# A change to a kernel

A Trainium2 kernel in Tile for eight cores. Each change is traced through the code before it is run; then its result is given, and at the end why.

## The inputs

From the reference program:

~~~python
kernel_name = 'mk_prb_d2_jaxref_r4_36f51a'
~~~

The reference program's inputs, by name, type and shape, before any split over the cores:

~~~text
L0_attn_x: bfloat16 [1, 2048, 512]
L0_attn_wq: bfloat16 [512, 512]
L0_attn_wk: bfloat16 [512, 128]
L0_attn_wv: bfloat16 [512, 128]
L0_attn_wo: bfloat16 [512, 512]
L0_ffn_W_up: bfloat16 [2048, 512]
L0_ffn_W_gate: bfloat16 [2048, 512]
L0_ffn_W_down: bfloat16 [512, 2048]
L1_attn_Wq: bfloat16 [512, 512]
L1_attn_bq: bfloat16 [512]
L1_attn_Wk: bfloat16 [512, 512]
L1_attn_bk: bfloat16 [512]
L1_attn_Wv: bfloat16 [512, 512]
L1_attn_bv: bfloat16 [512]
L1_attn_Wg: bfloat16 [512, 512]
L1_attn_bg: bfloat16 [512]
L1_ffn_Wa: bfloat16 [512, 1536]
L1_ffn_Wp: bfloat16 [512, 512]
L1_ffn_w_std: bfloat16 [16]
L1_ffn_w_rec: bfloat16 [16]
~~~

## The kernel

This version passes the check below. Parts that the changes do not touch are left out, as marked.

~~~python
import math
import ml_dtypes
import numpy as np
import concourse.bass as bass
from concourse import mybir
from concourse.kernels.custom_comms.mesh import (
    tile_mesh_allgather_device,
    tile_mesh_alltoall_device,
)
F32 = mybir.dt.float32
BF = mybir.dt.bfloat16
FH = mybir.dt.float16
# ... lines 13 to 16 left out
GROUPS = [list(range(8))]
# ... lines 18 to 37 left out
def bc(ap, axis, n):
    a = ap.unsqueeze(axis)
    shape = list(a.shape)
    shape[axis] = n
    return a.to_broadcast(shape)
def kernel(tc, ins, outs):
    nc = tc.nc
    out = outs[0]
    x = ins["L0_attn_x"]
    V, S, P, T = nc.vector, nc.scalar, nc.gpsimd, nc.tensor
    eye = np.eye(128, dtype=np.float32)
    idx = np.arange(128)
    upper = (idx[:, None] <= idx[None, :]).astype(np.float32)
    freq = 10000.0 ** (-(np.arange(8, dtype=np.float32) * (2.0 / 16)))
    phase = np.arange(2048, dtype=np.float32)[:, None] * freq[None, :]
    low = np.concatenate([np.arange(64), np.arange(64)])
    mS, mT = np.where(upper.T > 0, 0.0, -1e30), np.where(upper > 0, 0.0, -1e30)
    c_bf = nc.inline_tensor(
        np.concatenate([eye[low], eye[low + 64], mS[low], mS[low + 64], mT[low], mT[low + 64], mS, mT,
                        np.ones((128, 128)), (idx[:, None] == 0) * np.ones((128, 128)), upper], 1).astype(ml_dtypes.bfloat16), name="c_bf")
    c_id = nc.inline_tensor(eye.astype(ml_dtypes.bfloat16), name="c_id")
    c_fh = nc.inline_tensor(eye.astype(np.float16), name="c_fh")
    rope_t = np.repeat(np.stack([np.cos(phase), np.sin(phase)], 1).astype(np.float32), 2, axis=2)
    rope_t = rope_t.reshape(16, 128, 32).transpose(1, 0, 2).reshape(128, 512)
    c_f32 = nc.inline_tensor(
        np.ascontiguousarray(np.concatenate([upper, np.ones((128, 128)), eye, rope_t], 1).astype(np.float32)), name="c_f32")
    from contextlib import ExitStack
    with ExitStack() as es:
        pool = lambda name, bufs: es.enter_context(tc.tile_pool(name=name, bufs=bufs))
        cp = pool("const", 1)
# ... lines 68 to 75 stand in the diff
        def mm():
            return pmm.tile([128, 512], F32, name="mm")
        def mmh(dt):
            return pmm.tile([128, 4, 128], dt, name="mm")
        cid = cp.tile([128, 128], BF, name="cid")
        cfh = cp.tile([128, 128], FH, name="cfh")
        cbf = cp.tile([128, 1408], BF, name="cbf")
# ... lines 83 to 116 stand in the diff
        nc.sync.dma_start(out=cfh[:], in_=c_fh[:, :])
        idb = cid[:]
        h_e0, h_e1, h_s0, h_s1, h_t0, h_t1, maskS, maskST, onesb, e0, m01 = (cbf[:, i * 128:(i + 1) * 128] for i in range(11))
        idh = cfh[:]
        tri, ones32, id32 = (cf[:, i * 128:(i + 1) * 128] for i in range(3))
        ropet = cf[:, 384:896].rearrange("p (t c f) -> p t c f", t=16, c=2)
        wl = [cp.tile([128, 512], BF, name=f"wl{i}") for i in range(2)]
        for i, nm in enumerate("qkvg"):
            nc.sync.dma_start(out=wl[i // 2][64 * (i % 2):64 * (i % 2) + 64, :], in_=ins["L1_attn_W" + nm][:, :])
        brow = cp.tile([128, 256], BF, name="brow")
        wa = ins["L1_ffn_Wa"].rearrange("(k p) n -> p k n", p=128)
        was = cp.tile([128, 4, 192], BF, name="was")
        for o, w, base_ in ((0, 48, 0), (48, 48, 384), (96, 64, 768), (160, 16, 1280), (176, 16, 1408)):
            nc.sync.dma_start(out=was[:, :, o:o + w], in_=wa[:, :, bass.ds(pid * w + base_, w)])
        wsr = cp.tile([128, 2, 2], BF, name="wsr")
        nc.sync.dma_start(out=wsr[:, 0, :], in_=ins["L1_ffn_w_std"][:].partition_broadcast(128))
        nc.sync.dma_start(out=wsr[:, 1, :], in_=ins["L1_ffn_w_rec"][:].partition_broadcast(128))
        wo = cp.tile([128, 4, 512], BF, name="wo")
        nc.sync.dma_start(out=wo[:], in_=ins["L0_attn_wo"].rearrange("(k p) n -> p k n", p=128))
        wp = cp.tile([128, 4, 512], BF, name="wp")
        nc.sync.dma_start(out=wp[:], in_=ins["L1_ffn_Wp"].rearrange("(k p) n -> p k n", p=128))
        qT0 = [None] * 4
        qT1 = [None] * 4
        kT0 = [cp.tile([128, 512], BF, name=f"kT0_{c}") for c in range(4)]
        v0 = [cp.tile([128, 4, 17], FH, name=f"v0_{c}") for c in range(4)]
        kT1 = [cp.tile([128, 2, 512], BF, name=f"kT1_{c}") for c in range(4)]
        v1 = [cp.tile([128, 4, 2, 33], FH, name=f"v1_{c}") for c in range(4)]
        den = cp.tile([128, 4, 2, 4, 2], F32, name="den")
        mode = {"exact": False}
        qa0 = [cp.tile([128, 4, 4, 64], BF, name=f"qa0_{c}") for c in range(2)] * 2
        ka0 = [cp.tile([128, 4, 2, 64], BF, name=f"ka0_{c}") for c in range(2)] * 2
        qa1 = [cp.tile([128, 4, 2, 128], BF, name=f"qa1_{c}") for c in range(2)] * 2
        ka1 = [cp.tile([128, 4, 2, 128], BF, name=f"ka1_{c}") for c in range(2)] * 2
        for c in range(2):
            P.memset(qa0[c][:], 0.0)
            P.memset(ka0[c][:], 0.0)
            P.memset(ka0[c][:, :, :, 48:49], 1.0)
            if c == 0:
                zer = cp.tile([128, 256], FH, name="zer")
                P.memset(zer[:], 0.0)
                for c_ in range(4):
                    P.memset(v0[c_][:, :, 16:17], 1.0)
        def late_memsets():
            P.memset(brow[:], 0.0)
            for i, nm in enumerate("qkvg"):
                nc.sync.dma_start(out=brow[0:1, 64 * i:64 * i + 64], in_=ins["L1_attn_b" + nm][:].unsqueeze(0))
            for c in range(2):
                P.memset(qa1[c][:], 0.0)
                P.memset(ka1[c][:], 0.0)
                P.memset(ka1[c][:, :, :, 96:97], 1.0)
            for c in range(4):
                P.memset(v1[c][:, :, :, 32:33], 1.0)
            for pc in (1, 2):
                z = 4 - slot(pc + 1)
                P.memset(osnd[pc][:, z:z + 4, :], 0.0)
                P.memset(snds[pc][:, z:z + 4, :], 0.0)
        I32 = mybir.dt.int32
        def ln_stats(src, nm, rs):
            n = len(src)
            st = p2.tile([128, 4, 6], F32, name="bnst")
            mv = p2.tile([128, 4, 2], F32, name="bnmv")
            for t in range(n):
                V.bn_stats(out=st[:, t, :], in_=src[t])
                V.bn_aggr(out=mv[:, t, :], in_=st[:, t, :])
            V.tensor_scalar(nm, mv[:, :n, 0], -1.0, None, ALU.mult)
            ve = p2.tile([128, 4], F32, name="ve")
            V.tensor_scalar(ve[:, :n], mv[:, :n, 1], EPS, None, ALU.add)
            yi = p2.tile([128, 4], I32, name="yi")
            yj = p2.tile([128, 4], I32, name="yj")
            V.tensor_single_scalar(yi[:, :n], ve[:, :n].bitcast(I32), 1, ALU.logical_shift_right)
            V.tensor_scalar(yj[:, :n], yi[:, :n], -1.0, float(0x5F3759DF), ALU.mult, ALU.add)
            y = yj[:, :n].bitcast(F32)
            ta = p2.tile([128, 4], F32, name="ta")
            yb = p2.tile([128, 4], F32, name="yb")
            for dst in (yb[:, :n], rs):
                V.tensor_tensor(ta[:, :n], y, y, ALU.mult)
                V.scalar_tensor_tensor(ta[:, :n], ta[:, :n], -0.5, ve[:, :n], ALU.mult, ALU.mult)
                V.scalar_tensor_tensor(dst, ta[:, :n], 1.5, y, ALU.add, ALU.mult)
# ... lines 195 to 198 left out
        def own_stats():
            ln_stats([xo[:, i, :] for i in range(2)], ost[:, 0:2], ost[:, 2:4])
            tile_mesh_allgather_device(tc, allst[:], ost[:], "R p f -> S p R f", replica_groups=GROUPS, stream="s")
# ... lines 202 to 208 left out
        def shift0(ch, sq, rs, qa):
            ns = p2.tile([128, 4, 5], F32, name="ns0")
            V.tensor_reduce(ns[:], sq[:].rearrange("p t (h d) -> p t h d", h=5), AX.X, ALU.add)
            r2 = p2.tile([128, 4], F32, name="r20")
            V.tensor_tensor(r2[:], rs, rs, ALU.mult)
            V.tensor_tensor(ns[:], ns[:], bc(r2[:], 2, 5), ALU.mult)
            km = p2.tile([128, 1], F32, name="km0")
# ... lines 216 to 218 left out
            kx = cp.tile([1, 1], F32, name=f"kx{ch}")
            V.reduce_max(kx[:], ps[0:1, 0:128], axis=AX.X)
            if ch:
                V.tensor_tensor(kx[:], kx[:], kmax[ch - 1][:], ALU.max)
            kmax[ch] = kx
            ps = mm()
            T.matmul(ps[:, 0:1], lhsT=ones32[0:1, :], rhs=kx[:], start=True, stop=True)
            kb = p2.tile([128, 1], F32, name="kb0")
            V.tensor_copy(kb[:], ps[:, 0:1])
            b2 = p2.tile([128, 4, 4], F32, name="b20")
            V.tensor_scalar(b2[:], ns[:, :, 0:4], kb[:, 0:1], None, ALU.mult)
            bi = p2.tile([128, 4, 4], I32, name="bi0")
            V.tensor_single_scalar(bi[:], b2[:].bitcast(I32), 1, ALU.logical_shift_right)
            bj = p2.tile([128, 4, 4], I32, name="bj0")
            V.tensor_scalar(bj[:], bi[:], float(0x1FBB4F2E), None, ALU.add)
            bb = bj[:].bitcast(F32)
            c1 = p2.tile([128, 4, 4], F32, name="c10")
# ... lines 236 to 242 stand in the diff
                if not mode["exact"]:
                    ln_stats([xc[:, t, :] for t in range(4)], nm, rs)
                    col_sums()
            else:
                s0, hi = (4 * ch) % 8, ch // 2
                nm, rs = allst[:, s0:s0 + 4, hi], allst[:, s0:s0 + 4, 2 + hi]
            qT0[ch] = cp.tile([128, 2, 512], BF, name=f"qT_{ch}")
            xT = p2.tile([128, 4, 512], BF, name="xT")
            for t in range(4):
                ps = mmh(BF)
                for k in range(4):
                    T.transpose(ps[:, k, :], xc[:, t, k * 128:(k + 1) * 128], idb)
                (S.copy if first else V.tensor_copy)(xT[:, :, t * 128:(t + 1) * 128], ps[:])
            ps = mm()
            for t in range(4):
                for k in range(4):
                    T.matmul(ps[:, t * 96:(t + 1) * 96], lhsT=xT[:, k, t * 128:(t + 1) * 128], rhs=wqkv[:, k, :], start=k == 0, stop=k == 3)
            qkv = p2.tile([128, 4, 96], F32, name="qkv")
            for t in range(4):
                V.scalar_tensor_tensor(qkv[:, t, :], csum[:], nm[:, t:t + 1], ps[:, t * 96:(t + 1) * 96], ALU.mult, ALU.add)
            qk = qkv[:, :, 0:80]
            sq = p1.tile([128, 4, 80], F32, name="sq0")
            if not mode["exact"]:
                if first:
                    S.activation(sq[:], qk, ACT.Square)
                else:
                    P.tensor_tensor(sq[:], qk, qk, ALU.mult)
            E = V
            rt = p2.tile([128, 4, 2, 16], F32, name="ropers")
            E.tensor_tensor(rt[:].rearrange("p t c f -> p t (c f)"), ropet[:, ch * 4:ch * 4 + 4].rearrange("p t c f -> p t (c f)"), bc(rs, 2, 32), ALU.mult)
            q5 = qk.rearrange("p t (h d) -> p t h d", h=5)
            t1 = p1.tile([128, 4, 80], F32, name="ropec")
            t2 = p1.tile([128, 4, 80], F32, name="ropes")
            V.tensor_tensor(t1[:].rearrange("p t (h d) -> p t h d", h=5), q5, bc(rt[:, :, 0, :], 2, 5), ALU.mult)
            E.tensor_tensor(t2[:].rearrange("p t (h d) -> p t h d", h=5), q5, bc(rt[:, :, 1, :], 2, 5), ALU.mult)
            rot = p2.tile([128, 4, 80], F32, name="rot")
            rv, c_, s_ = (a[:].rearrange("p t (f c) -> p t f c", c=2) for a in (rot, t1, t2))
            V.tensor_tensor(rv[:, :, :, 0], c_[:, :, :, 0], s_[:, :, :, 1], ALU.subtract)
            V.tensor_tensor(rv[:, :, :, 1], c_[:, :, :, 1], s_[:, :, :, 0], ALU.add)
            qa, ka = qa0[ch], ka0[ch]
            q4 = rot[:, :, 0:64].rearrange("p t (h d) -> p t h d", h=4)
            k4 = rot[:, :, 64:80]
            V.tensor_copy(ka[:, :, 0, 0:16], k4)
            V.tensor_tensor(ka[:, :, 0, 32:48], k4, ka[:, :, 0, 0:16], ALU.subtract)
            E.tensor_copy(ka[:, :, 0, 16:32], ka[:, :, 0, 0:16])
            V.tensor_copy(ka[:, :, 1, 0:48], ka[:, :, 0, 0:48])
            V.tensor_copy(qa[:, :, :, 0:16], q4)
            V.tensor_copy(qa[:, :, :, 32:48], qa[:, :, :, 0:16])
            V.tensor_tensor(qa[:, :, :, 16:32], q4, qa[:, :, :, 0:16], ALU.subtract)
            if mode["exact"]:
                V.memset(qa[:, :, :, 48:49], 0.0)
            else:
                shift0(ch, sq, rs, qa)
                if first:
                    V.memset(qa[:, 0, :, 48:49], 0.0)
            E.tensor_tensor(v0[ch][:, :, 0:16], qkv[:, :, 80:96], bc(rs, 2, 16), ALU.mult)
            for pr in range(2):
                ps = mmh(BF)
                for t in range(4):
                    T.transpose(ps[:, t, :], qa[:, t, 2 * pr:2 * pr + 2, :].rearrange("p h c -> p (h c)"), idb)
                (S.copy if first else V.tensor_copy)(qT0[ch][:, pr, :], ps[:].rearrange("p t r -> p (t r)"))
            ps = mmh(BF)
            for t in range(4):
                T.transpose(ps[:, t, :], ka[:, t].rearrange("p h c -> p (h c)"), idb)
            (S.copy if first else V.tensor_copy)(kT0[ch][:], ps[:].rearrange("p t r -> p (t r)"))
        def first_rows():
            qa = qa0[0]
            for r in range(2):
                rr = slice(r * 64, r * 64 + 64)
                ps = mm()
                for pr in range(2):
                    o = ps[:, pr * 128:pr * 128 + 128]
                    T.matmul(o, lhsT=qT0[0][rr, pr, 0:128], rhs=kT0[0][rr, 0:128], start=True, stop=False)
                    T.matmul(o, lhsT=h_e0[rr, :], rhs=h_s0[rr, :], start=False, stop=False)
                    T.matmul(o, lhsT=h_e1[rr, :], rhs=h_s1[rr, :], start=False, stop=True)
                qd = qa[:, 0].rearrange("p (a r) c -> p a r c", r=2)
                V.tensor_reduce(qd[:, :, r, 48:49], ps[:, 0:256].rearrange("p (a k) -> p a k", a=2), AX.X, ALU.max, negate=True)
            ps = mmh(BF)
# ... lines 321 to 326 stand in the diff
            else:
                heads, qT, kT, vv, qa, vw = 1, qT1, kT1, v1, qa1, 33
            rows = 128 // heads
            mcol = 48 if layer == 0 else 96
            nk = 4 * b + 4
            def kT_ap(r, c):
                return kT[c][r * rows:(r + 1) * rows, :] if layer == 0 else kT[c][:, slab, :]
            if not exact:
                qm = qT[b][:, slab, :]
            else:
                for ti in range(4):
                    for r in range(heads):
                        mp = p4.tile([128, 5], F32, name="mp")
                        n = 0
                        for c in range(b + 1):
                            w = 512 if c < b else 128 * (ti + 1)
                            ps = mm()
                            T.matmul(ps[:, :w], lhsT=qT[b][r * rows:(r + 1) * rows, slab, ti * 128:(ti + 1) * 128], rhs=kT_ap(r, c)[:, :w],
                                     start=True, stop=c < b)
                            if c == b and layer == 1:
                                T.matmul(ps[:, w - 128:w], lhsT=idb, rhs=maskS, start=False, stop=True)
                            if c == b and layer == 0:
                                rr = slice(r * 64, r * 64 + 64)
                                T.matmul(ps[:, w - 128:w], lhsT=h_e0[rr, :], rhs=h_s0[rr, :], start=False, stop=False)
                                T.matmul(ps[:, w - 128:w], lhsT=h_e1[rr, :], rhs=h_s1[rr, :], start=False, stop=True)
                            V.reduce_max(mp[:, n:n + 1], ps[:, :w], axis=AX.X)
# ... lines 353 to 358 stand in the diff
                    T.transpose(ps[:, t, :], src, idb)
                qmt = p2.tile([128, 512], BF, name="qm")
                V.tensor_copy(qmt[:], ps[:].rearrange("p t r -> p (t r)"))
                qm = qmt[:]
            pv = ppv.tile([128, 4, heads, vw], F32, name="pv")
# ... lines 364 to 369 left out
            if layer == 0:
                order = list(range(nk)) if exact or b else [1, 2, 3, 0]
                for j in order:
                    d = j - 4 * b
                    pe_mask = exact or j == 0
# ... lines 375 to 381 stand in the diff
                            T.matmul(st[:, r, c0:c0 + 128], lhsT=h_e0[rr, :], rhs=h_t0[rr, :], start=False, stop=False)
                            T.matmul(st[:, r, c0:c0 + 128], lhsT=h_e1[rr, :], rhs=h_t1[rr, :], start=False, stop=True)
                    p_ = pt_pool.tile([128, 2, 512], FH if exact else BF, name="pt")
                    S.activation(p_[:, :, c0:], st[:, :, c0:], ACT.Exp, scale=0.25)
                    if d >= 0 and not pe_mask:
# ... lines 387 to 392 stand in the diff
                    p_ = pt_pool.tile([128, 2, 512], FH, name="pt")
                    for jj in range(2):
# ... lines 395 to 401 stand in the diff
                    if j0 < 4 * b:
# ... lines 403 to 408 stand in the diff
                V.tensor_scalar(rec[:], pv[:, :, :, vw - 1:vw], 1e-30, None, ALU.max)
                V.reciprocal(rec[:], rec[:])
            else:
                V.reciprocal(rec[:], pv[:, :, :, vw - 1:vw])
            V.tensor_tensor(dst, pv[:, :, :, 0:vw - 1], rec[:].to_broadcast([128, 4, heads, vw - 1]), ALU.mult)
        ffn = {}
        PIECE = (0, 0, 1, 2)
        F8 = mybir.dt.float8e4
        def slot(ch):
# ... lines 418 to 424 stand in the diff
            V.memset(sums[:], 0.0)
            for i in range(3):
                junk = p2.tile([128, 1024], BF, name="tmp2k")
                S.activation(junk[:], wraw[:, i * 1024:(i + 1) * 1024], ACT.Abs, accum_out=sums[:, i:i + 1])
            tile_mesh_allgather_device(tc, allsums[:], sums[:], "R p f -> S p R f", replica_groups=GROUPS, stream="s")
        def ffn_weights():
            ps = mm()
            T.matmul(ps[:, 0:32], lhsT=ones32, rhs=allsums[:].rearrange("p r f -> p (r f)"), start=True, stop=True)
            sc = cp.tile([128, 4], F32, name="fsc")
            V.tensor_reduce(sc[:], ps[:, 0:32].rearrange("p (r f) -> p f r", r=8), AX.X, ALU.add)
            V.tensor_scalar(sc[:], sc[:], 1.0 / (2048 * 512), 1e-8, ALU.mult, ALU.add)
            th = cp.tile([128, 2, 4], F32, name="fth")
            V.tensor_scalar(th[:, 0, :], sc[:], 0.5, None, ALU.mult)
            V.tensor_scalar(th[:, 1, :], sc[:], -0.5, None, ALU.mult)
            osc = cp.tile([128, 1], F32, name="osc")
            V.tensor_tensor(osc[:], sc[:, 0:1], sc[:, 1:2], ALU.mult)
            V.tensor_tensor(osc[:], osc[:], sc[:, 2:3], ALU.mult)
            V.tensor_scalar(osc[:], osc[:], 0.5, None, ALU.mult)
            ffn["osc"] = osc
            ffn["hup"] = th[:, 0, 0:1]
            for i in range(3):
                neg = p2.tile([128, 1024], BF, name="tmp2k")
                q = cp.tile([128, 1024], BF, name=f"x1_{i}")
                wf = wraw[:, i * 1024:(i + 1) * 1024]
# ... lines 449 to 467 stand in the diff
                V.tensor_scalar(xn[:], xo[:, i, :], ost[:, i:i + 1], ost[:, 2 + i:3 + i], ALU.add, ALU.mult)
                ps = mmh(FH)
# ... lines 470 to 496 stand in the diff
        def prep1():
            for i in range(2):
                ps = mmh(BF)
                for k in range(4):
# ... lines 501 to 526 stand in the diff
            of = o_rcv[:].rearrange("p r c -> p (r c)")
            for k in range(4):
                T.transpose(ps[:, k, :], of[:, k * 128:(k + 1) * 128], idh)
            oT = p2.tile([128, 4, 128], FH, name="oT")
            V.tensor_copy(oT[:], ps[:])
            acc = mm()
            for k in range(4):
                T.matmul(acc[:], lhsT=oT[:, k, :], rhs=wo[:, k, :], start=k == 0, stop=k == 3)
            x1[pc] = cp.tile([128, 512], F32, name=f"x1_{pc}")
            V.tensor_tensor(x1[pc][:], base[:, 1 if pc else 0, :], acc[:], ALU.add)
            st = p2.tile([128, 2], F32, name="midst")
            ln_stats([x1[pc][:]], st[:, 0:1], st[:, 1:2])
            xn = p2.tile([128, 512], FH, name="xn")
            V.tensor_scalar(xn[:], x1[pc][:], st[:, 0:1], st[:, 1:2], ALU.add, ALU.mult)
            ps = mmh(FH)
            for k in range(4):
# ... lines 543 to 557 stand in the diff
                for k in range(4):
                    T.matmul(ps[:, 0:448], lhsT=every[:, R, k * 128:(k + 1) * 128], rhs=w1[:, k, :], start=k == 0, stop=False)
                T.matmul(ps[:, 0:256], lhsT=e0, rhs=brow[:], start=False, stop=True)
                (V.tensor_copy if ch < 2 else S.copy)(pr[:, t, :], ps[:, 0:448])
# ... lines 562 to 568 stand in the diff
            for t in range(4):
                first = kv_state["n"] == 0
                T.matmul(cum[:, t * 64:(t + 1) * 64], lhsT=tri, rhs=kv[:, t, :], start=True, stop=first)
# ... lines 572 to 594 stand in the diff
                    ps = mmh(BF)
                    for t in range(4):
                        T.transpose(ps[:, t, :], src[:, t, h, :], idb)
                    (V.tensor_copy if ch < 2 else S.copy)(dst[:, h, :], ps[:].rearrange("p t r -> p (t r)"))
        def tail(pc, rcv):
            ps = mmh(FH)
            for k in range(4):
                T.transpose(ps[:, k, :], rcv[:, 1, 2 * k:2 * k + 2, :].rearrange("p r c -> p (r c)"), idh)
            yT = p2.tile([128, 4, 128], FH, name="oT")
            V.tensor_copy(yT[:], ps[:])
            acc = mm()
# ... lines 606 to 616 stand in the diff
        orcv = [None] * 3
        snds = [cp.tile([128, 8, 128], FH, name=f"snd{pc}") for pc in range(3)]
        rcvs = [None] * 3
# ... lines 620 to 637 stand in the diff
            dall = cp.tile([128, 8], F32, name="dall")
            tile_mesh_allgather_device(tc, dall[:], dmin[:], "R p f -> S p (R f)", replica_groups=GROUPS, stream="s")
            V.tensor_reduce(dmin[:], dall[:], AX.X, ALU.min)
            ps = mm()
# ... lines 642 to 646 left out
            V.tensor_copy(fl[:], dfl[:, 1:2])
            return nc.values_load(fl[0:1, 0:1], min_val=0, max_val=1)
        def run(exact):
            mode["exact"] = exact
# ... lines 651 to 695 stand in the diff
            run(True)
~~~

## The check

Each version is built for the chip and then run in the instruction-level simulator with its race detector on. The run must end, and the outputs must be finite and agree with the reference within bounds. A version can fail by a data race, a semaphore race, a deadlock, NaN or inf, wrong values, a read of memory that it has not written, or a refusal by the build. The simulator fills memory that was never written with NaN and refuses most reads of bytes that still belong to an earlier tile. Tile gives a tile its slot at its first write; tiles of one tag take their slots in the order in which the code first writes them, while other ready work may be reordered; a deadlock over slots is found when the kernel is built.

## Change 1, to the kernel above

~~~diff
--- before.py
+++ after.py
@@ -68,8 +68,8 @@
         p1 = pool("work1", 1)
         p2 = pool("work2", 2)
         p4 = pool("work4", 4)
-        p8 = pool("big", 5)
-        pt_pool = pool("pt", 7)
+        p16 = pool("big", 3)
+        pt_pool = pool("pt", 6)
         pst = es.enter_context(tc.psum_pool(name="pst", bufs=2))
         pmm = es.enter_context(tc.psum_pool(name="pmm", bufs=3))
         ppv = es.enter_context(tc.psum_pool(name="ppv", bufs=1))
@@ -83,34 +83,34 @@
         cf = cp.tile([128, 896], F32, name="cf")
         wqkv = cp.tile([128, 4, 96], BF, name="wqkv")
         xs = {}
-        def load_x(c2, halves):
-            t = p8.tile([128, 8, 512], BF, name="big8")
-            xr = x[0, c2 * 1024:(c2 + 1) * 1024, :].rearrange("(t p) d -> p t d", p=128)
-            for h in range(halves):
-                w = 8 // halves
-                nc.sync.dma_start(out=t[:, w * h:w * h + w], in_=xr[:, w * h:w * h + w])
-            xs[c2] = t
+        def big(shape, dt):
+            t = p16.tile([128, 8192], dt, name="big16")
+            n = int(np.prod(shape))
+            v = t[:, 0:n]
+            names = "abc"[:len(shape)]
+            return v.rearrange("p (" + " ".join(names) + ") -> p " + " ".join(names), **dict(zip(names, shape)))
+        def load_x(parts):
+            if 0 in parts:
+                xs[0] = big((16, 512), BF)
+            for a, b in ((0, 2), (2, 4), (4, 8), (8, 12), (12, 16)):
+                if a in parts:
+                    nc.sync.dma_start(out=xs[0][:, a:b], in_=x[0, a * 128:b * 128, :].rearrange("(t p) d -> p t d", p=128))
         S.dma_start(out=cid[:], in_=c_id[:, :])
         S.dma_start(out=wqkv[:, :, 0:64], in_=ins["L0_attn_wq"].rearrange("(k p) n -> p k n", p=128))
         S.dma_start(out=wqkv[:, :, 64:80], in_=ins["L0_attn_wk"].rearrange("(k p) n -> p k n", p=128))
         S.dma_start(out=wqkv[:, :, 80:96], in_=ins["L0_attn_wv"].rearrange("(k p) n -> p k n", p=128))
-        xs0 = p8.tile([128, 8, 512], BF, name="big8")
-        xs[0] = xs0
-        xr = x[0, 0:1024, :].rearrange("(t p) d -> p t d", p=128)
-        for h in range(2):
-            nc.sync.dma_start(out=xs0[:, 2 * h:2 * h + 2], in_=xr[:, 2 * h:2 * h + 2])
+        load_x((0, 2))
         nc.sync.dma_start(out=cbf[:], in_=c_bf[:, :])
         S.dma_start(out=cf[:], in_=c_f32[:, :])
         pid = nc.sync.partition_id()
         xo = cp.tile([128, 2, 512], BF, name="xo")
         for i in range(2):
             nc.sync.dma_start(out=xo[:, i, :], in_=x[0, bass.ds(pid * 128 + 1024 * i, 128), :])
-        wraw = p8.tile([128, 3072], BF, name="big8")
+        wraw = cp.tile([128, 3072], BF, name="wraw")
         wup = wraw[:, 0:1024].rearrange("p (a b) -> p a b", a=2)
         wgt = wraw[:, 1024:2048].rearrange("p (a b) -> p a b", a=2)
         wdn = wraw[:, 2048:3072].rearrange("p (a b) -> p a b", a=4)
-        nc.sync.dma_start(out=xs0[:, 4:8], in_=xr[:, 4:8])
-        load_x(1, 2)
+        load_x((4, 8, 12))
         nc.sync.dma_start(out=wup, in_=ins["L0_ffn_W_up"].rearrange("(e p) d -> p e d", p=128))
         nc.sync.dma_start(out=wgt, in_=ins["L0_ffn_W_gate"].rearrange("(e p) d -> p e d", p=128))
         nc.sync.dma_start(out=wdn, in_=ins["L0_ffn_W_down"].rearrange("(k p) e -> p k e", p=128))
@@ -236,7 +236,7 @@
             V.tensor_scalar(c1[:], bb, -1.04, 320.0, ALU.mult, ALU.add)
             V.scalar_tensor_tensor(qa[:, :, :, 48], bb, -0.2, c1[:], ALU.mult, ALU.min)
         def front0(ch):
-            xc = xs[ch // 2][:, 4 * (ch % 2):4 * (ch % 2) + 4, :]
+            xc = xs[0][:, 4 * ch:4 * ch + 4, :]
             first = ch == 0
             if first:
                 nm, rs = st0[:, 0:4], st0[:, 4:8]
@@ -321,6 +321,7 @@
             for pr in range(2):
                 T.transpose(ps[:, pr, :], qa[:, 0, 2 * pr:2 * pr + 2, :].rearrange("p h c -> p (h c)"), idb)
             V.tensor_copy(qT0[0][:, :, 0:128], ps[:, 0:2, :])
+        anchor = {}
         def attn(layer, b, slab, dst, exact=True):
             if layer == 0:
                 heads, qT, kT, vv, qa, vw = 2, qT0, kT0, v0, qa0, 17
@@ -353,6 +354,7 @@
                             n += 1
                         qs = qa[b][:, ti, 2 * slab + r, :] if layer == 0 else qa[b][:, ti, slab, :]
                         V.tensor_reduce(qs[:, mcol:mcol + 1], mp[:, :n], AX.X, ALU.max, negate=True)
+                    yield
                 ps = mmh(BF)
                 for t in range(4):
                     src = qa[b][:, t, 2 * slab:2 * slab + 2, :].rearrange("p h c -> p (h c)") if layer == 0 else qa[b][:, t, slab, :]
@@ -375,7 +377,7 @@
                     c0 = 128 * d if d > 0 else 0
                     st = pst.tile([128, 2, 512], F32, name="st")
                     for r in range(2):
-                        T.matmul(st[:, r, c0:], lhsT=kT_ap(r, j // 4)[:, (j % 4) * 128:(j % 4) * 128 + 128], rhs=qm[r * 64:(r + 1) * 64, c0:], start=True, stop=d < 0 or not pe_mask)
+                        anchor["pe"] = T.matmul(st[:, r, c0:], lhsT=kT_ap(r, j // 4)[:, (j % 4) * 128:(j % 4) * 128 + 128], rhs=qm[r * 64:(r + 1) * 64, c0:], start=True, stop=d < 0 or not pe_mask)
                     if d >= 0 and pe_mask:
                         for r in range(2):
                             rr = slice(r * 64, r * 64 + 64)
@@ -387,6 +389,7 @@
                         V.tensor_tensor(p_[:, :, c0:c0 + 128], p_[:, :, c0:c0 + 128], bc(m01, 1, 2), ALU.mult)
                     for r in range(2):
                         pv_add(j, r, p_[:, r, :], order)
+                    yield
             else:
                 for j0 in range(0, nk, 2):
                     st = pst.tile([128, 2, 512], F32, name="st")
@@ -395,7 +398,7 @@
                         j = j0 + jj
                         d = j - 4 * b
                         c0 = 128 * d if d > 0 else 0
-                        T.matmul(st[:, jj, c0:], lhsT=kT_ap(0, j // 4)[:, (j % 4) * 128:(j % 4) * 128 + 128], rhs=qm[:, c0:], start=True, stop=d < 0)
+                        anchor["pe"] = T.matmul(st[:, jj, c0:], lhsT=kT_ap(0, j // 4)[:, (j % 4) * 128:(j % 4) * 128 + 128], rhs=qm[:, c0:], start=True, stop=d < 0)
                         if d >= 0:
                             T.matmul(st[:, jj, c0:c0 + 128], lhsT=idb, rhs=maskST, start=False, stop=True)
                             S.activation(p_[:, jj, c0:], st[:, jj, c0:], ACT.Exp)
@@ -403,6 +406,7 @@
                         S.activation(p_[:], st[:], ACT.Exp)
                     for jj in range(2):
                         pv_add(j0 + jj, 0, p_[:, jj, :], list(range(nk)))
+                    yield
             rec = p2.tile([128, 4, heads, 1], F32, name=f"rec{layer}")
             if not exact:
                 V.tensor_copy(den[:, b, slab].unsqueeze(3), pv[:, :, :, vw - 1:vw])
@@ -418,7 +422,6 @@
             return (0, 4, 0, 4)[ch]
         allsums = cp.tile([128, 8, 4], F32, name="fsums")
         wq8 = {}
-        wm = cp.tile([128, 6, 512], BF, name="wm")
         base = cp.tile([128, 2, 512], F32, name="base")
         def ffn_sums():
             sums = cp.tile([128, 4], F32, name="fsum")
@@ -449,19 +452,24 @@
                 V.tensor_scalar(neg[:], wf, th[:, 1, i:i + 1], None, ALU.is_lt)
                 V.scalar_tensor_tensor(q[:], wf, th[:, 0, i:i + 1], neg[:], ALU.is_gt, ALU.subtract)
                 ffn[i] = q
-            n = 0
-            for i, e in ((0, 0), (1, 0), (0, 1), (1, 1), (2, 0), (2, 1)):
-                ps = mmh(BF)
-                for k in range(4):
-                    c = e * 512 + k * 128 if i < 2 else k * 256 + e * 128
-                    T.transpose(ps[:, k, :], ffn[i][:, c:c + 128], idb)
-                m_ = wm[:, n, :]
-                n += 1
-                V.tensor_copy(m_, ps[:].rearrange("p k c -> p (k c)"))
-                w8 = p8.tile([128, 8, 512], BF, name="big8")
-                tile_mesh_allgather_device(tc, w8[:], m_, "R p f -> S p R f", replica_groups=GROUPS, stream="w")
-                wq8[i, e] = w8
-        def ffn_rows():
+            wm = cp.tile([128, 3, 1024], BF, name="wraw")
+            for i in range(3):
+                for e in range(2):
+                    ps = mmh(BF)
+                    for k in range(4):
+                        c = e * 512 + k * 128 if i < 2 else k * 256 + e * 128
+                        T.transpose(ps[:, k, :], ffn[i][:, c:c + 128], idb)
+                    V.tensor_copy(wm[:, i, e * 512:(e + 1) * 512], ps[:].rearrange("p k c -> p (k c)"))
+            for i in range(3):
+                wq8[i] = big((8, 1024), BF)
+            with tc.collective(replica_groups=GROUPS, shared_outs=[wq8[0], wq8[1]], sems=1, stream="w") as cc:
+                (recv,) = cc.sems
+                inc = 0
+                for i in range(2):
+                    inc += cc.remote_dma_broadcast_einops(wq8[i], wm[:, i, :], remote_sem=recv, repeat="R p f -> S p R f")
+                cc.wait_inc(recv, inc, acquire=[wq8[0], wq8[1]])
+            tile_mesh_allgather_device(tc, wq8[2], wm[:, 2, :], "R p f -> S p R f", replica_groups=GROUPS, stream="w")
+        def ffn_up():
             xnT = cp.tile([128, 4, 256], FH, name="xnT")
             for i in range(2):
                 xn = p2.tile([128, 512], FH, name="xn")
@@ -470,27 +478,30 @@
                 for k in range(4):
                     T.transpose(ps[:, k, :], xn[:, k * 128:(k + 1) * 128], idh)
                 V.tensor_copy(xnT[:, :, i * 128:(i + 1) * 128], ps[:])
-            hid = cp.tile([128, 2, 8, 256], BF, name="hid")
+            hid = p1.tile([128, 4096], BF, name="pr1")[:].rearrange("p (e r c) -> p e r c", e=2, r=8)
+            ffn["hid"] = hid
             for e in range(2):
                 for R in range(0, 8, 2):
                     up = mm()
                     for r in range(2):
                         for k in range(4):
-                            T.matmul(up[:, r * 256:(r + 1) * 256], lhsT=wq8[0, e][:, R + r, k * 128:(k + 1) * 128], rhs=xnT[:, k, :], start=k == 0, stop=k == 3)
+                            T.matmul(up[:, r * 256:(r + 1) * 256], lhsT=wq8[0][:, R + r, e * 512 + k * 128:e * 512 + (k + 1) * 128], rhs=xnT[:, k, :], start=k == 0, stop=k == 3)
                     th = p1.tile([128, 512], F32, name="ftanh")
                     S.activation(th[:], up[:], ACT.Tanh, scale=ffn["hup"])
-                    sl = p2.tile([128, 512], F32, name="fsl")
+                    sl = p2.tile([128, 512], F32, name="tmp2k")
                     V.scalar_tensor_tensor(sl[:], th[:], 1.0, up[:], ALU.add, ALU.mult)
                     gt = mm()
                     for r in range(2):
                         for k in range(4):
-                            T.matmul(gt[:, r * 256:(r + 1) * 256], lhsT=wq8[1, e][:, R + r, k * 128:(k + 1) * 128], rhs=xnT[:, k, :], start=k == 0, stop=k == 3)
+                            T.matmul(gt[:, r * 256:(r + 1) * 256], lhsT=wq8[1][:, R + r, e * 512 + k * 128:e * 512 + (k + 1) * 128], rhs=xnT[:, k, :], start=k == 0, stop=k == 3)
                     V.tensor_tensor(hid[:, e, R:R + 2].rearrange("p e r -> p (e r)"), sl[:], gt[:], ALU.mult)
+                    yield
+        def ffn_down():
             for i in range(2):
                 dn = mm()
                 for e in range(2):
                     for R in range(8):
-                        T.matmul(dn[:], lhsT=hid[:, e, R, i * 128:(i + 1) * 128], rhs=wq8[2, e][:, R, :], start=R + e == 0, stop=R + e == 8)
+                        T.matmul(dn[:], lhsT=ffn["hid"][:, e, R, i * 128:(i + 1) * 128], rhs=wq8[2][:, R, e * 512:(e + 1) * 512], start=R + e == 0, stop=R + e == 8)
                 V.scalar_tensor_tensor(base[:, i, :], dn[:], ffn["osc"][:, 0:1], xo[:, i, :], ALU.mult, ALU.add)
         w1 = cp.tile([128, 4, 448], BF, name="w1")
         cs1 = cp.tile([128, 2, 32], F32, name="cs1")
@@ -501,26 +512,26 @@
                     T.transpose(ps[:, k, :], wl[i][:, k * 128:(k + 1) * 128], idb)
                 V.tensor_copy(w1[:, :, i * 128:(i + 1) * 128], ps[:])
             ra = cp.tile([128, 2, 2], F32, name="ra")
-            P.tensor_scalar(ra[:, 0, :], wsr[:, 1, :], 0.1, None, ALU.is_gt)
-            P.tensor_scalar(ra[:, 1, :], ra[:, 0, :], -1.0, 1.0, ALU.mult, ALU.add)
+            V.tensor_scalar(ra[:, 0, :], wsr[:, 1, :], 0.1, None, ALU.is_gt)
+            V.tensor_scalar(ra[:, 1, :], ra[:, 0, :], -1.0, 1.0, ALU.mult, ALU.add)
             sq = cp.tile([128, 2, 2], F32, name="sq1")
-            P.tensor_scalar(sq[:], wsr[:], 1e-8, None, ALU.max)
+            V.tensor_scalar(sq[:], wsr[:], 1e-8, None, ALU.max)
             for h in range(2):
                 ql = was[:, :, 160 + 8 * h:168 + 8 * h]
                 kl = was[:, :, 176 + 8 * h:184 + 8 * h]
-                P.tensor_copy(w1[:, :, 256 + 32 * h:280 + 32 * h], was[:, :, 24 * h:24 * h + 24])
-                P.tensor_copy(w1[:, :, 320 + 32 * h:344 + 32 * h], was[:, :, 48 + 24 * h:72 + 24 * h])
+                V.tensor_copy(w1[:, :, 256 + 32 * h:280 + 32 * h], was[:, :, 24 * h:24 * h + 24])
+                V.tensor_copy(w1[:, :, 320 + 32 * h:344 + 32 * h], was[:, :, 48 + 24 * h:72 + 24 * h])
                 t = p1.tile([128, 4, 4, 8], F32, name="seltmp")
-                P.tensor_scalar(t[:, 0], kl, ra[:, 0, h:h + 1], None, ALU.mult)
-                P.tensor_scalar(t[:, 1], ql, ra[:, 1, h:h + 1], None, ALU.mult)
-                P.tensor_scalar(t[:, 2], ql, ra[:, 0, h:h + 1], None, ALU.mult)
-                P.tensor_scalar(t[:, 3], kl, ra[:, 1, h:h + 1], None, ALU.mult)
-                P.tensor_tensor(w1[:, :, 280 + 32 * h:288 + 32 * h], t[:, 0], t[:, 1], ALU.add)
-                P.tensor_tensor(w1[:, :, 344 + 32 * h:352 + 32 * h], t[:, 2], t[:, 3], ALU.add)
+                V.tensor_scalar(t[:, 0], kl, ra[:, 0, h:h + 1], None, ALU.mult)
+                V.tensor_scalar(t[:, 1], ql, ra[:, 1, h:h + 1], None, ALU.mult)
+                V.tensor_scalar(t[:, 2], ql, ra[:, 0, h:h + 1], None, ALU.mult)
+                V.tensor_scalar(t[:, 3], kl, ra[:, 1, h:h + 1], None, ALU.mult)
+                V.tensor_tensor(w1[:, :, 280 + 32 * h:288 + 32 * h], t[:, 0], t[:, 1], ALU.add)
+                V.tensor_tensor(w1[:, :, 344 + 32 * h:352 + 32 * h], t[:, 2], t[:, 3], ALU.add)
                 isq = 1.0 / math.sqrt(32.0)
                 for (o, a, w) in ((0, 0, 24), (24, 1, 8)):
-                    P.tensor_scalar(cs1[:, h, o:o + w], sq[:, a, h:h + 1].to_broadcast([128, w]), isq, None, ALU.mult)
-            P.tensor_copy(w1[:, :, 384:448], was[:, :, 96:160])
+                    V.tensor_scalar(cs1[:, h, o:o + w], sq[:, a, h:h + 1].to_broadcast([128, w]), isq, None, ALU.mult)
+            V.tensor_copy(w1[:, :, 384:448], was[:, :, 96:160])
         x1 = {}
         def mid(pc, o_rcv):
             ps = mmh(FH)
@@ -543,15 +554,15 @@
                 T.transpose(ps[:, k, :], xn[:, k * 128:(k + 1) * 128], idh)
             mine = p2.tile([128, 512], FH, name="xn1mine")
             V.tensor_copy(mine[:], ps[:].rearrange("p k r -> p (k r)"))
-            every = p8.tile([128, 8, 512], FH, name="big8")
-            tile_mesh_allgather_device(tc, every[:], mine[:], "R p f -> S p R f", replica_groups=GROUPS, stream="a")
+            every = big((8, 512), FH)
+            tile_mesh_allgather_device(tc, every, mine[:], "R p f -> S p R f", replica_groups=GROUPS, stream="a")
             return every
         kvacc = cp.tile([128, 64], F32, name="kvacc")
         kv_state = {"n": 0}
         def front1(ch, every):
             snd = snds[PIECE[ch]]
             qT1[ch] = cp.tile([128, 2, 512], BF, name=f"qT_{ch}")
-            pr = p8.tile([128, 4, 448], F32, name="big8")
+            pr = p1.tile([128, 2048], F32, name="pr1")[:, 0:1792].rearrange("p (t c) -> p t c", t=4)
             for t in range(4):
                 R = slot(ch) + t
                 ps = mm()
@@ -562,7 +573,7 @@
             th = p2.tile([128, 4, 64], F32, name="gth")
             S.activation(th[:], pr[:, :, 192:256], ACT.Tanh, scale=0.5)
             kv = p2.tile([128, 4, 64], F32, name="kv")
-            P.tensor_tensor(kv[:], pr[:, :, 64:128], pr[:, :, 128:192], ALU.mult)
+            V.tensor_tensor(kv[:], pr[:, :, 64:128], pr[:, :, 128:192], ALU.mult)
             u = p2.tile([128, 4, 64], F32, name="gu")
             V.scalar_tensor_tensor(u[:], th[:], 1.0, pr[:, :, 0:64], ALU.add, ALU.mult)
             cum = mm()
@@ -572,23 +583,23 @@
                 if not first:
                     T.matmul(cum[:, t * 64:(t + 1) * 64], lhsT=ones32, rhs=kvacc[:], start=False, stop=True)
                 if first:
-                    P.tensor_copy(kvacc[:], kv[:, t, :])
+                    V.tensor_copy(kvacc[:], kv[:, t, :])
                 else:
-                    P.tensor_tensor(kvacc[:], kvacc[:], kv[:, t, :], ALU.add)
+                    V.tensor_tensor(kvacc[:], kvacc[:], kv[:, t, :], ALU.add)
                 kv_state["n"] += 1
             s0 = slot(ch)
             V.scalar_tensor_tensor(snd[:, s0:s0 + 4, 0:64], cum[:, 0:256].rearrange("p (t c) -> p t c", t=4), 0.5, u[:], ALU.mult, ALU.mult)
-            P.tensor_copy(v1[ch][:, :, :, 0:32], pr[:, :, 384:448].rearrange("p t (h d) -> p t h d", h=2))
+            V.tensor_copy(v1[ch][:, :, :, 0:32], pr[:, :, 384:448].rearrange("p t (h d) -> p t h d", h=2))
             qs = p2.tile([128, 4, 2, 32], F32, name="qs1")
             V.tensor_tensor(qs[:], pr[:, :, 256:320].rearrange("p t (h d) -> p t h d", h=2), bc(cs1[:], 1, 4), ALU.mult)
             qa, ka = qa1[ch], ka1[ch]
             q, k = qs[:], pr[:, :, 320:384].rearrange("p t (h d) -> p t h d", h=2)
             V.memset(qa[:, :, :, 96:97], 0.0)
             V.tensor_copy(qa[:, :, :, 0:32], q)
-            P.tensor_copy(qa[:, :, :, 64:96], qa[:, :, :, 0:32])
+            V.tensor_copy(qa[:, :, :, 64:96], qa[:, :, :, 0:32])
             V.tensor_tensor(qa[:, :, :, 32:64], q, qa[:, :, :, 0:32], ALU.subtract)
             V.tensor_copy(ka[:, :, :, 0:32], k)
-            P.tensor_copy(ka[:, :, :, 32:64], ka[:, :, :, 0:32])
+            V.tensor_copy(ka[:, :, :, 32:64], ka[:, :, :, 0:32])
             V.tensor_tensor(ka[:, :, :, 64:96], k, ka[:, :, :, 0:32], ALU.subtract)
             for src, dst in ((qa, qT1[ch]), (ka, kT1[ch])):
                 for h in range(2):
@@ -606,11 +617,11 @@
             for k in range(4):
                 T.matmul(acc[:], lhsT=yT[:, k, :], rhs=wp[:, k, :], start=k == 0, stop=k == 3)
             res = p2.tile([128, 8, 64], F32, name="tmp2k")
-            P.tensor_tensor(res[:], x1[pc][:].rearrange("p (r c) -> p r c", r=8), rcv[:, 0], ALU.add)
+            V.tensor_tensor(res[:], x1[pc][:].rearrange("p (r c) -> p r c", r=8), rcv[:, 0], ALU.add)
             fo = p2.tile([128, 512], BF, name="xn1mine")
             V.tensor_tensor(fo[:], res[:].rearrange("p r c -> p (r c)"), acc[:], ALU.add)
-            fin = p8.tile([128, 8, 512], BF, name="big8")
-            tile_mesh_allgather_device(tc, fin[:], fo[:], "R p f -> S p R f", replica_groups=GROUPS, stream="a")
+            fin = big((8, 512), BF)
+            tile_mesh_allgather_device(tc, fin, fo[:], "R p f -> S p R f", replica_groups=GROUPS, stream="a")
             r0, n, s0 = ((0, 8, 0), (1024, 4, 0), (1536, 4, 4))[pc]
             nc.sync.dma_start(out=out[0, r0:r0 + 128 * n, :].rearrange("(r p) d -> p r d", p=128), in_=fin[:, s0:s0 + n, :])
         osnd = [cp.tile([128, 8, 64], FH, name=f"osnd{pc}") for pc in range(3)]
@@ -620,18 +631,23 @@
         def l0_attn(ch):
             s0 = slot(ch)
             for pr in range(2):
-                attn(0, ch, pr, osnd[PIECE[ch]][:, s0:s0 + 4, 32 * pr:32 * pr + 32].rearrange("p t (h d) -> p t h d", h=2), exact=mode["exact"])
+                yield from attn(0, ch, pr, osnd[PIECE[ch]][:, s0:s0 + 4, 32 * pr:32 * pr + 32].rearrange("p t (h d) -> p t h d", h=2), exact=mode["exact"])
         def l0_exchange(pc):
             orcv[pc] = p2.tile([128, 8, 64], FH, name="orcv")
             tile_mesh_alltoall_device(tc, orcv[pc][:], osnd[pc][:], replica_groups=GROUPS, stream="a")
         def l1_attn(ch):
             s0 = slot(ch)
             for h in range(2):
-                attn(1, ch, h, snds[PIECE[ch]][:, s0:s0 + 4, 64 + 32 * h:96 + 32 * h].unsqueeze(2))
+                yield from attn(1, ch, h, snds[PIECE[ch]][:, s0:s0 + 4, 64 + 32 * h:96 + 32 * h].unsqueeze(2))
         def l1_out(pc):
             rcvs[pc] = p2.tile([128, 2, 8, 64], FH, name="rcv")
             tile_mesh_alltoall_device(tc, rcvs[pc][:], snds[pc][:], "R p S (a c) -> S p a R c", sizes={"a": 2}, replica_groups=GROUPS, stream="a")
-            tail(pc, rcvs[pc])
+        def adv(g, n=1000):
+            for _ in range(n):
+                if next(g, g) is g:
+                    break
+        def behind():
+            return tc.issue_after(anchor["pe"].ins)
         def flag_of():
             dmin = cp.tile([128, 1], F32, name="dmin")
             V.tensor_reduce(dmin[:], den[:].rearrange("p a b c d -> p (a b c d)"), AX.X, ALU.min)
@@ -651,45 +667,77 @@
             kv_state["n"] = 0
             fast = not exact
             if exact:
-                load_x(0, 2)
-                load_x(1, 2)
+                load_x((0, 2, 4, 8, 12))
             front0(0)
             if fast:
                 first_rows()
                 own_stats()
                 late_memsets()
-            l0_attn(0)
+            a0, a1, a2, a3 = (l0_attn(c) for c in range(4))
+            b0, b1, b2, b3 = (l1_attn(c) for c in range(4))
+            adv(a0)
+            front0(1)
             if fast:
                 ffn_sums()
-            front0(1)
+            adv(a1, 2)
+            front0(2)
             if fast:
-                ffn_weights()
-            front0(2)
-            l0_attn(1)
+                with behind():
+                    ffn_weights()
+            adv(a1)
             l0_exchange(0)
+            front0(3)
+            adv(a2, 4)
             if fast:
-                ffn_rows()
                 prep1()
-            ev0 = mid(0, orcv[0])
-            front0(3)
-            l0_attn(2)
+                up = ffn_up()
+                for _ in range(8):
+                    adv(a2, 2)
+                    with behind():
+                        adv(up, 1)
+                adv(up)
+            adv(a2)
             l0_exchange(1)
-            front1(0, ev0)
-            front1(1, ev0)
-            ev1 = mid(1, orcv[1])
-            l0_attn(3)
+            adv(a3, 2)
+            if fast:
+                with behind():
+                    ffn_down()
+            adv(a3, 2)
+            with behind():
+                ev0 = mid(0, orcv[0])
+            adv(a3, 4)
+            with behind():
+                ev1 = mid(1, orcv[1])
+            adv(a3, 4)
+            with behind():
+                front1(0, ev0)
+            adv(a3, 6)
+            with behind():
+                front1(1, ev0)
+            adv(a3, 8)
+            with behind():
+                front1(2, ev1)
+            adv(a3)
             l0_exchange(2)
-            l1_attn(0)
-            front1(2, ev1)
-            ev2 = mid(2, orcv[2])
-            l1_attn(1)
+            adv(b0)
+            with behind():
+                ev2 = mid(2, orcv[2])
+            adv(b1)
             l1_out(0)
-            front1(3, ev2)
-            l1_attn(2)
+            adv(b2, 8)
+            with behind():
+                front1(3, ev2)
+            adv(b2)
+            with behind():
+                tail(0, rcvs[0])
             l1_out(1)
             flag = flag_of() if fast else None
-            l1_attn(3)
+            adv(b3, 11)
+            with behind():
+                tail(1, rcvs[1])
+            adv(b3)
             l1_out(2)
+            tail(2, rcvs[2])
             return flag
         flag = run(False)
         with tc.If(flag > 0):
~~~

### Trace

1. The hunks in order.
 - Pools: `big` goes from 5 slots to 3 slots of [128,8192] 2-byte (16 KiB); `pt` 7 to 6.
 - Loads: `load_x` fills one 16-block x tile; `wraw` moves to `cp`.
 - `front0` indexes `xs[0]` by `4*ch`.
 - `attn` becomes a generator with `anchor["pe"]` and `yield`s.
 - `wm` moves from its own tile to name `wraw`. Three `wq8` tiles replace six; two go in one collective with one semaphore `recv`.
 - `ffn_rows` splits into `ffn_up` (generator) and `ffn_down`; `hid` moves to tag `pr1`, `sl` to `tmp2k`.
 - `prep1`, `front1`, `tail`: P operations become V operations; `pr` moves to `pr1`; `every` and `fin` come from `big`.
 - `run`: a new order of fronts, attention pieces, mids and tails.

2. Does space hold? Changed rows: big 40 to 48 KiB, pt 14 to 12, `wm` 6 out and `wraw` 6 in, `hid` 8 out and `pr1` 8 in, `fsl` 4 out. The net is +2 KiB. Printed const tiles come to about 92768 bytes (among them `qT_` 8192, `kT1` 8192, `wo`+`wp` 8192, `x1_` 6144, `snd` 6144, `wraw` 6144). work1 is 14592, work2 is 2 x 21568 = 43136, work4 128, big 49152, pt 12288. The sum is 212064, against about 212,800. About 750 bytes remain for the left-out small tiles (`csum`, `st0`, `ost`, `allst`). Those lines are not printed. `csum` at 96 floats is 384, and the statistics tiles are small, so a fit is plausible but narrow.

3. Is x complete before use? `load_x((0, 2))` allocates and fills blocks 0 to 3; `load_x((4, 8, 12))` fills 4 to 15. Pieces (0,2),(2,4),(4,8),(8,12),(12,16) cover all 16. `front0(3)` reads 12:16, which is written. In exact mode all five parts are loaded into a fresh tile.

4. Can the three big slots deadlock? First writes in order: x in slot 0, `wq8[0]` in 1, `wq8[1]` in 2, `wq8[2]` needs x released. x is last read by `front0(3)`, coded after `ffn_weights`, but `front0(3)` needs nothing from `wq8`, and ready work may be scheduled ahead. `behind()` only holds `ffn_weights` instructions behind an older a1 matmul. Then `ev0` needs one of the `wq8` released by `ffn_up`, `ev1` the next, and `ev2` the slot of `wq8[2]` after `ffn_down`. `tail(0)`'s `fin` needs `ev0`, read by `front1(0)` and `front1(1)`, both coded earlier; `tail(1)` needs `ev1`, read by `front1(2)`; `tail(2)` needs `ev2`, read by `front1(3)`. No cycle appears.

5. `wraw` reuse: `wm` needs the raw weights released. Their readers are `ffn_sums` and the `wf` comparisons, all before the first `V.tensor_copy(wm[...])`. `pr1` has one slot: `hid` is last read in `ffn_down`, coded before `front1(0)`. Closed by that order.

6. The joined collective: `inc` adds two broadcasts and `cc.wait_inc(recv, inc, acquire=[wq8[0], wq8[1]])` waits for the whole total before either is read. A partial fill cannot satisfy the total.

7. Weight slices: for i < 2, `wm[:, i, e*512+k*128...]` holds the transpose of columns `e*512+k*128`, and the matmul reads `e * 512 + k * 128`. For i = 2, e selects a 512-wide half, read as `wq8[2][:, R, e * 512:(e + 1) * 512]`. These match.

8. Suspended generators: `pv` has one PSUM buffer, and `adv(a1, 2)` leaves it open across `front0(2)`, which uses `pmm` only. No second attention opens before the first ends: a1 ends before a2 starts, a2 before a3, a3 before b0. `tail` and `mid` use `mm`, not `pv`.

9. Moving P work to V: all operands in `prep1` and `front1` are SBUF, and `res` adds two SBUF tiles. V may read and write these.

10. The buffers doubled by `* 2` need care under the new order. `qa0[2]` is `qa0[0]`; `front0(2)` comes after `adv(a0)` has finished. `front0(3)` rewrites `qa0[1]` after `adv(a1)`. Safe in both modes.

11. For layer 1, `qa1 = [cp.tile(...) for c in range(2)] * 2`, so `qa1[2]` is the same tile as `qa1[0]`. Who reads `qa1[0]` last? `l1_attn` calls `attn(1, ch, h, ...)` without `exact`, so the default `exact=True` holds even in the fast run. That path writes `qs = qa[b][:, ti, slab, :]` column 96 and then transposes `src = qa[b][:, t, slab, :]` into `qm`. The scores of b0 therefore use the query bytes in `qa1[0]` at the time b0 runs, not `qT1[0]` (which serves only the maximum).

12. Order in `run` now: `front1(0, ev0)`, `front1(1, ev0)`, `adv(a3, 8)`, `front1(2, ev1)`, `adv(a3)`, `l0_exchange(2)`, then `adv(b0)`. `front1(2)` runs `V.tensor_copy(qa[:, :, :, 0:32], q)` with `qa = qa1[2]`, over chunk 0's queries. Formerly `l1_attn(0)` stood before `front1(2, ev1)`. Could Tile protect this? It tracks accesses in code order: b0's read is coded after the overwrite, so the dependency delivers chunk 2's queries, race-free.

13. Trip by hand, b0, h = 0: `mp` comes from `qT1[0]` (chunk 0) and `kT1[0]`; column 96 gets minus that maximum; `qm` holds chunk 2's 512 queries with chunk 0's shift. The exponentials against keys 0 to 511 are those of tokens 1024 to 1535. `snds[0][:, 0:4, 64:128]` receives these for tokens 0 to 511, and `tail(0)` writes them into the output. The mask keeps the first key for each row, so the denominator stays positive; a mismatched shift could overflow the fp16 `p_`, but only if a score exceeds the maximum by about 11.

14. The same for the others: b1 uses `qa1[1]`, rewritten by `front1(3)` only after `adv(b1)`, so it is intact. b2 reads `qa1[0]` with chunk 2's queries, correct apart from column 96, which it rewrites. `kT1[c]` and `qT1[c]` are separate per chunk. Only chunk 0 is damaged.

15. The exact rerun under `tc.If` uses the same order and so cannot repair it. The forecast: the build is likely to succeed with little room left, nothing hangs, and the first 512 rows of the output carry attention computed with the wrong queries. The fault is certain on every schedule. Wrong finite values are expected; overflow in `p_` and the narrow space total are the lesser possibilities.

Verdict before the run: it gives wrong values (chance of passing: 4 in 100).

### Result

The version produced NaN or inf.

~~~text
concourse.bass_interp.WorkerFailure: Worker process crashed during simulation: 1 (exit code 1), 2 (exit code 1), 3 (exit code 1), 4 (exit code 1), 5 (exit code 1), 6 (exit code 1), 7 (exit code 1), 8 (exit code 1)
Worker 1 raised bass_rust.NonfiniteError: dt.float32@st_2570_set:[[1024, 128], [1, 512]]_acted has 2 nonfinite elements, 0.0030517578125%
(The other workers' errors are in this exception's `raised`, and on stderr.)
~~~

## Trying a fix

Steps 11 to 13 found this fault. The message fits the mismatched shift of step 13: `st_2570_set`, read as [[1024, 128], [1, 512]], is one 512-column half of a layer-1 `st`, likely key block 0 in b0, and 2 of its 65536 exponentials came out nonfinite.

~~~diff
--- before.py
+++ after.py
@@ -715,10 +715,9 @@
             with behind():
                 front1(1, ev0)
-            adv(a3, 8)
-            with behind():
-                front1(2, ev1)
             adv(a3)
             l0_exchange(2)
             adv(b0)
+            with behind():
+                front1(2, ev1)
             with behind():
                 ev2 = mid(2, orcv[2])
~~~

`front1(2, ev1)` now rewrites `qa1[0]` only after b0 has read it, and b2, its first user, still follows. No tile is added, so the space total stands. `ev1` is held longer, but its last reader precedes `ev2` in the code, and `pr1` keeps its order. The order of the collectives is unchanged. The remaining risk is a fault later in the run, in the tails or the reuse of `big`, that the overflow hid. Chance of passing: 84 in 100.

The patched version passed the check.

The pass confirms the cause: once b0 read `qa1[0]` before `front1(2, ev1)` rewrote it, the values agreed (the patched version was not run on a chip). It does not show which value overflowed. The patch cures the fault and gives up `front1(2, ev1)`'s place among a3's pieces. Four separate `qa1` tiles, zeroed alike, would also end the sharing, but they take 4096 bytes more per partition. Step 2 counts only about 750 bytes left, so by that count space would first have to be freed elsewhere.

## Why change 1 failed

The rule that decides the case: a tile shared by two chunks may be rewritten for the later one only after the last read for the earlier one. The sharing comes from the `* 2` that ends the `qa1` line. Tile follows accesses in code order, so it orders the early overwrite and raises no race. Before the change, `l1_attn(0)` stood ahead of `front1(2, ev1)` and protected these lines.

On a chip the run would be harmed too: the printed order gives chunk 0 the wrong queries (not run).

The trace in hindsight. Steps 11 and 12 found the cause. Its effect was misjudged: step 13 noted the possible overflow of `p_`, and step 15 ranked it below finite wrong values. It was assumed that another row's scores stay within about 11 of the subtracted maximum. Nothing printed bounds them once the shift belongs to different queries. Column 96 guards the exponential only when the maximum and `qm` come from the same rows.

Step 13 is also false in "so the denominator stays positive". An unmasked key does not help if its exponential underflows, and an exact-mode row uses plain `V.reciprocal(rec[:], pv[:, :, :, vw - 1:vw])`, without the 1e-30 floor. Overflow was met first.

The build got through, so the narrow space total of step 2 held. The patched version keeps the shared tiles and passed with the reordering of `front1(2, ev1)` alone.

To carry over. When stages are reordered, check every tile that two chunks share, such as those in a list built with `* 2`, for a later chunk's write that now precedes an earlier chunk's last read. If the mixed operand feeds an exponential shifted by a maximum of other rows, expect that overflow may be met before wrong finite values.
